# A change to a kernel

A Trainium2 kernel in raw Bass. Each change is traced through the code before it is run; then its result is given, and at the end why.

## The inputs

From the reference program:

~~~python
kernel_name = 'mk_adj_preln_d2_adj_r2_3a23d5'
_drawn_inputs = setup_inputs
def setup_inputs(seed: int=0):
    np.random.seed(seed)
    _w = jnp.asarray
    def _rec_inputs():
        import jax
        import jax.numpy as jnp
        _gk = jax.random.key(seed)
        x = -0.000929 + 1 * jax.random.normal(jax.random.fold_in(_gk, 1), (4096, 128), jnp.float32)
        _a = jax.random.bernoulli(jax.random.fold_in(_gk, 2), 0.00390625, (4096, 4096))
        _a = jnp.logical_or(_a, jnp.eye(4096, dtype=bool))
        _af = _a.astype(jnp.float32)
        adj = _af
        return (x, adj)
    x, adj = _rec_inputs()
    def _L0_gnn_setup():
        import jax, jax.numpy as jnp
        import numpy as np
        N, DIN, DOUT = (4096, 128, 128)
        NEG = -9000000000000000.0
        ALPHA = 0.2
        key = jax.random.key(seed)
        kx, ka, kw, ks, kr = jax.random.split(key, 5)
        X = jax.random.normal(kx, (N, DIN), dtype=jnp.float32)
        A = (jax.random.uniform(ka, (N, N)) < 0.01).astype(jnp.float32)
        A = A.at[jnp.arange(N), jnp.arange(N)].set(1.0)
        lim_w = float(np.sqrt(6.0 / (DIN + DOUT)))
        W = jax.random.uniform(kw, (DOUT, DIN), jnp.float32, -lim_w, lim_w)
        b = jnp.zeros((DOUT,), jnp.float32)
        lim_a = float(np.sqrt(6.0 / (DOUT + 1)))
        a_s = jax.random.uniform(ks, (DOUT, 1), jnp.float32, -lim_a, lim_a)
        a_r = jax.random.uniform(kr, (DOUT, 1), jnp.float32, -lim_a, lim_a)
        return {'X': X, 'A': A, 'W': W, 'b': b, 'a_s': a_s, 'a_r': a_r}
    _L0_gnn_all = _L0_gnn_setup()
    _L0_gnn_in = {k: v for k, v in _L0_gnn_all.items() if k in ('W', 'b', 'a_s', 'a_r')}
    del _L0_gnn_all
    def _L1_gnn_setup():
        import jax, jax.numpy as jnp
        import numpy as np
        N, D = (4096, 128)
        EDGE_PROB = 0.005
        COS_EPS = 1e-08
        key = jax.random.key(seed)
        kx, ka = jax.random.split(key)
        x = jax.random.normal(kx, (N, D), dtype=jnp.float32)
        adj = (jax.random.uniform(ka, (N, N)) < EDGE_PROB).astype(jnp.float32)
        return {'t': jnp.float32(0.0), 'x': x, 'adj': adj, 'alpha': jnp.float32(0.5), 'beta': jnp.float32(1.0)}
    _L1_gnn_all = _L1_gnn_setup()
    _L1_gnn_in = {k: v for k, v in _L1_gnn_all.items() if k in ('t', 'alpha', 'beta')}
    del _L1_gnn_all
    return {'x': x, 'adj': adj, 'L0_gnn_W': _L0_gnn_in['W'], 'L0_gnn_b': _L0_gnn_in['b'], 'L0_gnn_a_s': _L0_gnn_in['a_s'], 'L0_gnn_a_r': _L0_gnn_in['a_r'], 'L1_gnn_t': _L1_gnn_in['t'], 'L1_gnn_alpha': _L1_gnn_in['alpha'], 'L1_gnn_beta': _L1_gnn_in['beta']}
def setup_inputs(seed=0):
    import zlib
    import numpy as np
    out = dict(_drawn_inputs(seed))
    spreads = {'L0_gnn_b': (0.0, 0.1)}
    factors = {}
    for name, (base, spread) in spreads.items():
        noise = np.random.default_rng([zlib.crc32(name.encode()), seed]).standard_normal(out[name].shape)
        drawn = base * np.exp(spread * noise) if base else spread * noise
        out[name] = jnp.asarray(drawn.astype(out[name].dtype))
    for name, factor in factors.items():
        out[name] = (out[name] * factor).astype(out[name].dtype)
    return out
~~~

## The kernel

This version passes the check below. Parts that the changes do not touch are left out, as marked.

~~~python
from contextlib import ExitStack
import concourse.bass as bass
from concourse import mybir
ALU = mybir.AluOpType
ACT = mybir.ActivationFunctionType
F32 = mybir.dt.float32
F16 = mybir.dt.float16
BF16 = mybir.dt.bfloat16
U8 = mybir.dt.uint8
U16 = mybir.dt.uint16
AX = mybir.AxisListType
P = 128
SLOPE = 0.2
LN_EPS = 1e-5
COS_EPS = 1e-8
HN_SCALE = 256.0
DH_SCALE = 1024.0
# ... lines 18 to 23 stand in the diff
    CW = 1024
    C = N // CW
    R = CW // P
    HW = CW // 2
    RH = R // 2
    A = D + 1
    BK = 3
    NT = C * T
    SLOTS = 4
    ASLOTS = 4
    TP = T // 2
    assert D == P and N == C * CW
    assert T * EDGE < 256
    def bank(r):
        return r // BK, (r % BK) * A
    BANKS = [(k, min(BK, R - BK * k)) for k in range((R + BK - 1) // BK)]
    def wait(engine, semaphore, value):
        if not (isinstance(value, int) and value <= 0):
            engine.wait_ge(semaphore, value)
    with ExitStack() as ctx:
        def sb(name, shape, dt=F32):
            return ctx.enter_context(nc.sbuf_tensor(name, shape, dt))
        def sem(name):
            return ctx.enter_context(nc.semaphore(name))
# ... lines 48 to 60 stand in the diff
        bst = sb("bst", [P, R, 6])
        mv = sb("mv", [P, 2, R, 2])
        pow_in = sb("pow_in", [P, 3, T])
        rstd = sb("rstd", [P, T])
        dis = sb("dis", [P, T])
        invn = sb("invn", [P, T])
        half = sb("half", [P, T])
        nmr = sb("nmr", [P, T])
        ssq = sb("ssq", [P, T])
        disd = sb("disd", [P, T])
        vj = sb("vj", [P, T])
        gj = sb("gj", [P, T])
        rden = sb("rden", [P, R])
        sc = sb("sc", [P, 16])
        (C_RMAX, C_RTOP, C_M8R, C_M2R, C_MBS, C_BAS, C_EMA, C_SIG, C_MSIG,
# ... lines 76 to 81 stand in the diff
            return ap.rearrange("p a b -> p (a b)")
        SHIFT = 16
        cb = cbuf[:, SHIFT:SHIFT + N]
        h1 = cbuf[:, SHIFT:SHIFT + N].rearrange("p (t d) -> p t d", d=D)
        hp = cbuf[:, :].bitcast(F16)[:, 0:T * (2 * D + 1)].rearrange("p (t a) -> p t a", a=2 * D + 1)
        late = flat(adj8[:, NT - T:NT, :]).bitcast(F32)
        h0T = late[:, 0:T * D]
# ... lines 89 to 94 stand in the diff
        alpha, beta = wk[:, 3 * P + 2:3 * P + 3], wk[:, 3 * P + 3:3 * P + 4]
# ... lines 96 to 106 stand in the diff
        hparts = wt[:, 1, :].bitcast(F16).rearrange("p (k t d) -> p k t d", k=2, d=D)
        ps = ctx.enter_context(nc.psum_tensor("ps", [P, 8, 512], F32))
        def area(k):
            return flat(ps[:, 2 * k:2 * k + 2, :])
        def first_bank(c):
            return 4 * (c % 2)
# ... lines 113 to 118 stand in the diff
        def buffers(n):
            return 3 if n < (C - 1) * T + THIRD_UNTIL else 2
        def weights(n):
            b = n % buffers(n)
            return wt3 if b == 2 else wt[:, b, :]
        x_loaded = [sem(f"x_loaded{q}") for q in range(C)]
        w_loaded = sem("w_loaded")
        stage_loaded = [sem(f"stage_loaded{s}") for s in range(SLOTS)]
        adj_kept = sem("adj_kept")
        consts_ready = sem("consts_ready")
        pow_asked = sem("pow_asked")
        pow_done = sem("pow_done")
# ... lines 131 to 136 stand in the diff
        h0T_ready = sem("h0T_ready")
        H_psum = sem("H_psum")
        H_kept = sem("H_kept")
        s_psum = sem("s_psum")
        rmax_part = sem("rmax_part")
# ... lines 142 to 145 left out
        vg_ready = sem("vg_ready")
        c_raw = sem("c_raw")
        scal_ready = sem("scal_ready")
        g_ready = sem("g_ready")
        c_ready = sem("c_ready")
        p_ready = sem("p_ready")
        p_used = sem("p_used")
        count_step = sem("count_step")
        degb_ready = sem("degb_ready")
        deg_psum = sem("deg_psum")
# ... lines 156 to 185 left out
        POW_LN0 = [q + 1 for q in range(C)]
        def POW_DIS(c):
            return C + 2 * c + 1
        def POW_LN1(c):
            return C + 2 * c + 2
        POW_NORM = (3 * C + 1, 3 * C + 2)
# ... lines 192 to 199 left out
        H_BANK = (4, 4, 0, 4)
        G_PARTS = [(0, 2), (2, R)] + [(q * R, (q + 1) * R) for q in range(1, C)]
        block = ctx.enter_context(nc.Block())
        @block.sync
        def _(sp):
            sp.dma_start(par_sb, params).then_inc(w_loaded, 16)
            sp.dma_start(wtr[:, 0:D], WT).then_inc(w_loaded, 16)
            for q in range(C):
                sp.dma_start(res[:, q * R:(q + 1) * R, :], xt[:, q * R:(q + 1) * R, :]).then_inc(x_loaded[q], 16)
# ... lines 209 to 220 left out
            for k, (t0, t1) in enumerate(pieces):
                sp.wait_ge(out_ready, k + 1)
                sp.dma_start(ot[:, t0:t1, :], res[:, t0:t1, :]).then_inc(stored, 16)
            sp.wait_ge(stored, 16 * len(pieces))
        @block.gpsimd
        def _(pool):
            pool.memset(ident[:, :], 0.0).then_inc(consts_ready, 1)
            pool.memset(half[:, :], -0.5).then_inc(consts_ready, 1)
            pool.memset(ones[:, :], 1.0).then_inc(consts_ready, 1)
            pool.memset(ones16[:, :], 1.0).then_inc(consts_ready, 1)
            pool.memset(onesb[:, :], 1.0).then_inc(consts_ready, 1)
            pool.memset(hcol[:, :], H_SCALE).then_inc(consts_ready, 1)
# ... lines 233 to 250 stand in the diff
            nc.scalar.activation(col(C_BAS), ps[:, 7, 131:132], ACT.Copy).then_inc(wprod_kept, 1)
            nc.scalar.activation(ws_sb, ps[:, 7, 0:P], ACT.Copy).then_inc(wprod_kept, 1)
            nc.scalar.activation(col(C_EMA), alpha, ACT.Exp, scale=-1.0).then_inc(scal_ready, 1)
            def keep(g, slots=range(SLOTS)):
                for s in slots:
                    act.wait_ge(stage_loaded[s], 16 * g + 16)
                    nc.scalar.activation(adj8[:, g * SLOTS + s, :], stage[:, s, :], ACT.Copy,
                                         scale=EDGE).then_inc(adj_kept, 1)
            def norm0(q):
                act.wait_ge(nmr_ready, q + 1)
                for t in range(q * R, (q + 1) * R):
                    ins = normalize(h0[:, t, :], t)
                ins.then_inc(h0_ready[q], 1)
            def keep_h0T(q):
                act.wait_ge(h0T_psum, q + 1)
                nc.scalar.activation(h0T[:, q * CW:(q + 1) * CW], area(q % 2), ACT.Copy).then_inc(h0T_ready, 1)
# ... lines 267 to 270 left out
            keep(0, (1,))
            keep_h0T(1)
            keep_h0T(2)
            keep(0, (2, 3))
            keep_h0T(3)
            keep(1)
            act.wait_ge(shift_ready, 1)
            def c_exp(q):
# ... lines 279 to 293 stand in the diff
                for r in rows:
                    ins = normalize(h1[:, c * R + r, :], c * R + r)
                if R - 1 in rows:
                    ins.then_inc(h1_ready, 1)
            AHEAD = 5
            with act.Fori(3 * C - 1, GC + AHEAD) as g:
                keep(g)
            act.wait_ge(g_ready, len(G_PARTS))
# ... lines 302 to 306 left out
            keep(C * GC - 1)
            def dis_h(q, rows=range(R)):
                act.wait_ge(pow_done, POW_DIS(q))
                for r in rows:
                    t = q * R + r
                    ins = nc.scalar.activation(dh[:, t, 0, :], h1[:, t, :], ACT.Copy, scale=dis[:, t:t + 1])
                if R - 1 in rows:
                    ins.then_inc(dh_hi, 1)
            def squares(q):
# ... lines 316 to 322 stand in the diff
                ins.then_inc(ssq_ready, 1)
            act.wait_ge(adj_kept, NT)
            for q in range(C - 1):
                dis_h(q)
# ... lines 327 to 329 left out
            def widen(c, hf, g, place=None):
                for s in range(ASLOTS // 2, ASLOTS):
                    slot, used = a16_slot(c, hf, g, s, place)
                    wait(act, a16_used, used)
                    nc.scalar.activation(a16[:, slot, :], adj8[:, c * T + g * ASLOTS + s, hf * HW:(hf + 1) * HW],
                                         ACT.Copy).then_inc(a16_act, 1)
            def make_hn(c, hf):
                for t in range(RH):
                    tile = c * R + hf * RH + t
                    ins = nc.scalar.activation(hn[:, t, :], row(h1, tile), ACT.Copy, scale=invn[:, bass.ds(tile, 1)])
                ins.then_inc(hn_ready, 1)
            def hnT_high(sub, hf):
                act.wait_ge(hnT_psum, sub)
                w = bass.ds((sub - 1) * HW, HW)
                nc.scalar.activation(hnT[:, 0, w], ps[:, 4 + hf, :], ACT.Copy).then_inc(hnT_hi, 1)
            def high_hp(c):
                nc.scalar.activation(hparts[:, 0, :, :], h1[:, bass.ds(c * R, R), :], ACT.Copy,
                                     scale=H_SCALE).then_inc(hp_hi, 1)
# ... lines 348 to 358 left out
            for place, (hf, g) in enumerate(FIRST_GROUPS):
                if place < 2:
                    act.wait_ge(p_used, NT - 1 + place)
# ... lines 362 to 379 left out
            act.wait_ge(pow_done, POW_NORM[1])
# ... lines 381 to 386 left out
            def expo(n, par):
                act.wait_ge(z_ready, n + 1)
                nc.scalar.activation(area(par), area(par), ACT.Exp, bias=col(C_NB),
                                     scale=col(C_BSC)).then_inc(q_ready, 1)
            def y_high(n, par):
                act.wait_ge(y_ready, n + 1)
                wait(act, y_used, n - 1)
                nc.scalar.activation(yp[:, par, 0, :], wt[:, par, :], ACT.Copy,
                                     scale=Y_SCALE).then_inc(yhi_ready, 1)
            act.wait_ge(a16_used, 2 * NT)
# ... lines 397 to 401 left out
            def keep_sums(c):
                wait(act, out_ready, c)
                for k, n in BANKS:
                    if k < len(BANKS) - 1:
                        act.wait_ge(sums_ready, c * (len(BANKS) - 1) + k + 1)
                    else:
                        act.wait_ge(y_used, (c + 1) * T)
                    nc.scalar.activation(fin[:, k * BK:k * BK + n, :], accs(4, k, n), ACT.Copy).then_inc(sums_kept, 1)
# ... lines 410 to 421 left out
            expo(NT - 1, 1)
            y_high(NT - 2, 0)
            y_high(NT - 1, 1)
        @block.tensor
        def _(pe):
            pe.wait_ge(w_loaded, 16 * 2)
            pe.matmul(ps[:, 7, 0:P], w_sb, as_sb, start=True, stop=True)
# ... lines 429 to 437 stand in the diff
                    pe.wait_ge(h0T_ready, q - 1)
                for t in range(R):
                    mm = pe.transpose(area(q % 2)[:, t * P:(t + 1) * P], h0[:, q * R + t, :], ident[:, :])
                mm.then_inc(h0T_psum, 1)
            def project(q):
# ... lines 443 to 448 stand in the diff
                    pe.wait_ge(H_kept, (q + 1) // 2)
                for t in range(R):
                    mm = pe.matmul(acc(H_BANK[q], t, A), h0T[:, (q * R + t) * P:(q * R + t + 1) * P], wtr,
                                   start=True, stop=True)
                mm.then_inc(H_psum, 1)
            def scores(q, parts=range(CW // 512)):
                for f in parts:
                    mm = pe.matmul(ps[:, (0 if q == 0 else 4) + f, :], ws_sb,
# ... lines 457 to 463 stand in the diff
            turn_h0(2)
            project(1)
            turn_h0(3)
            project(2)
            project(3)
            pe.wait_ge(H_kept, 3)
            scores(0, (0,))
            pe.wait_ge(rmax_part, 1)
# ... lines 472 to 488 stand in the diff
                for m in range(k, k + 3):
                    attend(c, m, k0)
# ... lines 491 to 497 stand in the diff
                if c == 0:
                    pe.wait_ge(g_ready, 1)
                    attend(0, 0)
                    scores(1)
                    pe.wait_ge(g_ready, 2)
                    for k in range(1, 4):
                        attend(0, k)
                    for q in range(2, C):
                        pe.wait_ge(g_ready, q + 1)
# ... lines 507 to 509 left out
                    pe.wait_ge(g_ready, len(G_PARTS))
                    done = 4 + 3 * (C - 2)
                else:
                    if c == 1:
                        pe.wait_ge(c_raw, C)
                    else:
# ... lines 516 to 522 stand in the diff
                        attend_three(c, done)
                        done = THIRD_UNTIL // 2
                with pe.Fori(0, (TP - done) // 3) as kk:
                    attend_three(c, done, 3 * kk)
            degrees(C - 1)
            def diffuse(c, hf, t, place=None):
                s = t % ASLOTS
                if place is None:
                    slot, before = s, (2 * c + hf) * (T // 2) + (t - s) // 2
                else:
                    slot, before = (place % 2) * ASLOTS + s, place * (ASLOTS // 2)
                pe.wait_ge(a16_dve if s < ASLOTS // 2 else a16_act, before + s % (ASLOTS // 2) + 1)
                if t % R == 0:
                    pe.wait_ge(dh_lo, t // R + 1)
                for r in range(RH):
                    mm = pe.matmul(ps[:, 2 * hf + r // 2, (r % 2) * 2 * D:(r % 2 + 1) * 2 * D],
                                   a16[:, slot, r * P:(r + 1) * P], dh[:, t, :, :].rearrange("p k d -> p (k d)"),
                                   start=t == 0 and r % 2 == 0, stop=t == T - 1, skip_group_check=True)
                mm.then_inc(a16_used, 1)
            def turn_hn(c, hf):
                pe.wait_ge(hn_ready, 2 * c + hf + 1)
                for t in range(RH):
                    mm = pe.transpose(ps[:, 4 + hf, t * P:(t + 1) * P], hn[:, t, :], ident[:, :])
                mm.then_inc(hnT_psum, 1)
# ... lines 547 to 563 left out
            def cosine(c, t, n, par):
                wait(pe, y_ready, n - 1)
                if isinstance(n, int) and n < 2:
                    pe.wait_ge(d_free[par], C)
                for a, b in ((0, 0), (0, 1), (1, 0)):
                    for f in range(CW // 512):
                        mm = pe.matmul(ps[:, 2 * par + f, :], hnT[:, a, bass.ds(t * P, P)],
                                       hnT[:, b, bass.ds(c * CW + f * 512, 512)],
                                       start=(a, b) == (0, 0), stop=a == 1, skip_group_check=True)
                mm.then_inc(z_ready, 1)
            def weigh(t, n, par, c=None):
                first, last = c is not None and t == 0, c is not None and t == T - 1
                pe.wait_ge(ylo_ready, n + 1)
                for r in range(R):
                    if first and r % BK == 0:
                        wait(pe, sums_kept, ((c - 1) * len(BANKS) + r // BK + 1) if c >= 1 else 0)
                    hi, lo = (yp[:, par, k, r * P:(r + 1) * P] for k in range(2))
                    pe.matmul(acc(4, r, A), hi, hp[:, t, 0:A], start=first and r % BK == 0, stop=False,
                              skip_group_check=True)
                    pe.matmul(acc(4, r, D), hi, hp[:, t, A:A + D], start=False, stop=False, skip_group_check=True)
                    mm = pe.matmul(acc(4, r, A), lo, hp[:, t, 0:A], start=False, stop=False, skip_group_check=True)
                    if last and r % BK == BK - 1:
                        mm.then_inc(sums_ready, 1)
                mm.then_inc(y_used, 1)
            def sum_h1(tiles):
                for t in tiles:
                    pe.matmul(ps[:, 7, 0:A], ones16[:, :], hp[:, t, 0:A], start=(t == 0), stop=False,
                              skip_group_check=True)
                    mm = pe.matmul(ps[:, 7, 0:D], ones16[:, :], hp[:, t, A:A + D], start=False, stop=(t == T - 1),
# ... lines 593 to 620 left out
        def _(dve):
            class Chain:
                def __init__(self, semaphore, base=0):
                    self.semaphore, self.base, self.k = semaphore, base, 0
                def link(self, ins):
                    self.k += 1
                    ins.then_inc(self.semaphore, 1)
                    dve.wait_ge(self.semaphore, self.base + self.k)
            pro = Chain(dve_step)
            def row_stats(c, rows):
                for t in rows:
                    ins = nc.vector.bn_stats(bst[:, t, :], res[:, c * R + t, :])
                pro.link(ins)
            def ask_rstd(c, m=0):
                for t in range(R):
                    ins = nc.vector.bn_aggr(mv[:, m, t, :], bst[:, t, :])
                pro.link(ins)
                nc.vector.tensor_scalar(pow_in[:, 0, c * R:(c + 1) * R], mv[:, m, :, 1], LN_EPS, None,
                                        ALU.add).then_inc(pow_asked, 1)
# ... lines 640 to 642 left out
            def mean_shift(c, answer, m=0):
                dve.wait_ge(pow_done, answer)
                w = slice(c * R, (c + 1) * R)
                nc.vector.scalar_tensor_tensor(out=nmr[:, w], in0=mv[:, m, :, 0], scalar=-1.0, in1=rstd[:, w],
                                               op0=ALU.mult, op1=ALU.mult).then_inc(nmr_ready, 1)
            def center(q, m):
                w = slice(q * R, (q + 1) * R)
                pro.link(nc.vector.tensor_tensor(h0[:, w, :], res[:, w, :],
                                                 mv[:, m, :, 0:1].broadcast_to([P, R, D]), ALU.subtract))
            def norm0(q):
                dve.wait_ge(pow_done, POW_LN0[q])
                w = slice(q * R, (q + 1) * R)
                nc.vector.scalar_tensor_tensor(
                    out=h0[:, w, :], in0=h0[:, w, :], scalar=0.0, in1=rstd[:, w].unsqueeze(2).broadcast_to([P, R, D]),
                    op0=ALU.max, op1=ALU.mult).then_inc(h0_ready[q], 1)
            def keep_H(q):
# ... lines 659 to 667 stand in the diff
            statistics(1, 1)
            mean_shift(0, POW_LN0[0], 0)
            dve.wait_ge(x_loaded[2], 16)
            statistics(2, 0)
            mean_shift(1, POW_LN0[1], 1)
# ... lines 673 to 681 left out
            pro.link(nc.vector.tensor_scalar(col(C_T), col(C_EMA), 1.0, None, ALU.add))
            pro.link(nc.vector.reciprocal(col(C_SIG), col(C_T)))
            nc.vector.tensor_scalar(col(C_MSIG), col(C_SIG), -1.0, -1.0, ALU.mult, ALU.add)
            nc.vector.tensor_scalar(col(C_BSC), beta, 1.0 / HN_SCALE ** 2, None, ALU.mult)
            nc.vector.scalar_tensor_tensor(out=col(C_NB), in0=beta, scalar=-1.0, in1=beta, op0=ALU.mult, op1=ALU.min)
            pro.link(nc.vector.tensor_scalar(col(C_AS), col(C_BAS), -(1 - SLOPE), None, ALU.mult))
            for q in range(1, C - 1):
                keep_H(q)
# ... lines 690 to 702 stand in the diff
            nc.vector.tensor_reduce(sc[0:1, C_RTOP:C_RTOP + 1], ps[0:1, 7, 256:256 + P], AX.X,
                                    ALU.max).then_inc(rmax_one, 1)
            keep_last(*BANKS[1])
            dve.wait_ge(rmax_all, 1)
            nc.vector.tensor_scalar(col(C_M2R), ps[:, 7, 400:401], -SLOPE, None, ALU.mult)
# ... lines 708 to 770 stand in the diff
                for t in rows:
                    t += q * R
                    ins = nc.vector.scalar_tensor_tensor(out=dh[:, t, 1, :], in0=h1[:, t, :], scalar=dis[:, t:t + 1],
                                                         in1=dh[:, t, 0, :], op0=ALU.mult, op1=ALU.subtract)
# ... lines 775 to 797 stand in the diff
                edge_pair(c, 1)
                invert_den(c - 1)
                add_attention(c - 1, low)
                edge_pair(c, 2)
                add_attention(c - 1, high)
# ... lines 803 to 805 left out
                row_stats(c - 1, low)
                edge_pair(c, 4)
                row_stats(c - 1, high)
                edge_pair(c, 5)
                ask_rstd(c - 1)
# ... lines 811 to 824 stand in the diff
                for s in range(ASLOTS // 2):
                    slot, used = a16_slot(c, hf, g, s, place)
                    wait(dve, a16_used, used)
                    nc.vector.tensor_copy(a16[:, slot, :],
                                          adj8[:, c * T + g * ASLOTS + s, hf * HW:(hf + 1) * HW]).then_inc(a16_dve, 1)
            def take_diffusion(chain, c, hf, part):
                dve.wait_ge(a16_used, FIRST_DONE[hf] if isinstance(c, int) and c == 0 else (2 * c + hf + 1) * T)
                for r in range(RH):
                    tile = c * R + hf * RH + r
                    o = (r % 2) * 2 * D + part * D
                    ins = nc.vector.scalar_tensor_tensor(
                        out=row(res, tile), in0=ps[:, 2 * hf + r // 2, o:o + D], scalar=disd[:, bass.ds(tile, 1)],
                        in1=row(res, tile), op0=ALU.mult, op1=ALU.add)
                if part:
                    chain.link(ins)
                else:
                    ins.then_inc(d_free[hf], 1)
            def hnT_low(sub, hf):
                dve.wait_ge(hnT_hi, sub)
                w = bass.ds((sub - 1) * HW, HW)
                nc.vector.tensor_tensor(hnT[:, 1, w], ps[:, 4 + hf, :], hnT[:, 0, w], ALU.subtract).then_inc(hnT_lo, 1)
            def drop_h1(chain, c):
                w = bass.ds(c * R, R)
                chain.link(nc.vector.scalar_tensor_tensor(out=res[:, w, :], in0=h1[:, w, :], scalar=col(C_MSIG),
# ... lines 849 to 854 left out
            def place_hp(c):
# ... lines 856 to 858 left out
                nc.vector.tensor_copy(hp[:, w, A:A + D], hparts[:, 1, :, :]).then_inc(hp_ready, 1)
# ... lines 860 to 875 left out
            def ask_norms(which, w):
                dve.wait_ge(ssq_ready, C - 1 + which)
                nc.vector.tensor_scalar(pow_in[:, 2, w], ssq[:, w], COS_EPS ** 2, 1.0 / HN_SCALE ** 2,
                                        ALU.max, ALU.mult).then_inc(pow_asked, 1)
            for place, (hf, g) in enumerate(FIRST_GROUPS):
                if place < 2:
                    dve.wait_ge(p_used, NT - 1 + place)
# ... lines 883 to 1018 left out
~~~

## The check

Each version is built for the chip and then run in the instruction-level simulator with its race detector on. The run must end, and the outputs must be finite and agree with the reference within bounds. A version can fail by a data race, a semaphore race, a deadlock, NaN or inf, wrong values, a read of memory that it has not written, or a refusal by the build. The simulator fills memory that was never written with NaN and refuses most reads of bytes that still belong to an earlier tile.

## Change 1, to the kernel above

~~~diff
--- before.py
+++ after.py
@@ -18,6 +18,14 @@
 H_SCALE = 64.0
 EDGE = 4.0
 Y_SCALE = 16.0
+U32 = mybir.dt.uint32
+I32 = mybir.dt.int32
+HALVES = 2
+P_SCALE = 32768.0
+G_SCALE = 16384.0
+HIGH_BITS = 0xFFFFE000
+H_MAX = 11.4
+TINY = 1e-30
 def gat_then_cosine_diffusion(nc, x, adjT, WT, params, out):
     N, D = x.shape
     T = N // P
@@ -48,13 +56,13 @@
         adj8 = sb("adj8", [P, NT, CW], U8)
         stage = sb("stage", [P, SLOTS, CW])
         cbuf = sb("cbuf", [P, T * A])
-        gbuf = sb("gbuf", [P, T, A])
+        gbuf = sb("gbuf", [P, T, 2 * A], F16)
         res = sb("res", [P, T, D])
         wt = sb("wt", [P, 2, CW])
         degs = sb("degs", [P, 2, HW], U16)
         degb = sb("degb", [P, CW], BF16)
         ident = sb("ident", [P, P])
-        ones = sb("ones", [1, P])
+        ones = sb("ones", [P, P])
         ones16 = sb("ones16", [P, P], F16)
         onesb = sb("onesb", [P, 2], BF16)
         hcol = sb("hcol", [P, R], F16)
@@ -76,6 +84,8 @@
          C_BSC, C_NB, C_E0, C_AS, C_T) = range(14)
         def col(k):
             return sc[:, k:k + 1]
+        def halves(words):
+            return words.bitcast(F16).rearrange("p (i k) -> p k i", k=HALVES)
         def row(ap, t):
             return ap[:, bass.ds(t, 1), :].squeeze(1)
         def flat(ap):
@@ -89,6 +99,10 @@
         h0 = late[:, T * D:2 * T * D].rearrange("p (t d) -> p t d", d=D)
         wt3 = flat(adj8[:, NT - 4:NT, :]).bitcast(F32)
         wk = flat(adj8[:, NT - T - 4:NT - T, :]).bitcast(F32)
+        wk2 = flat(adj8[:, NT - T - 8:NT - T - 4, :]).bitcast(F32)
+        abs_w, bound, tau, abs_b = (wk2[:, k * P:(k + 1) * P] for k in range(4))
+        H32 = flat(adj8[:, NT - T - 25:NT - T - 8, :]).bitcast(F32)[:, 0:T * A].rearrange("p (t a) -> p t a", a=A)
+        c_high = flat(adj8[:, NT - 8:NT - 4, :]).bitcast(F32)
         par_sb = wk[:, 0:4 * P + 4]
         w_sb, as_sb, bc_sb = wk[:, 0:P], wk[:, P:2 * P], wk[:, 2 * P:3 * P]
         ar_as = wk[:, 3 * P:3 * P + 2]
@@ -96,11 +110,12 @@
         brow = wk[:, 3 * P + 4:4 * P + 5]
         wtr = wk[:, 4 * P + 8:4 * P + 8 + A]
         ws_sb = wk[:, 6 * P:7 * P]
-        adj_pairs = flat(adj8[:, :, :]).bitcast(U16).rearrange("p (n i) -> p n i", i=HW)
+        adj_words = flat(adj8[:, :, :]).bitcast(I32).rearrange("p (n i) -> p n i", i=CW // 4)
+        degw = flat(degs[:, :, :]).bitcast(I32).rearrange("p (k i) -> p k i", k=2)
         dh = flat(stage[:, :, :]).bitcast(F16).rearrange("p (t k d) -> p t k d", k=2, d=D)
         yp = flat(stage[:, 0:2, :]).bitcast(F16).rearrange("p (b k i) -> p b k i", b=2, k=2)
         fin = flat(stage[:, 2:4, :])[:, 0:R * A].rearrange("p (r a) -> p r a", a=A)
-        hnT = flat(gbuf[:, :, :])[:, 0:N].bitcast(F16).rearrange("p (k i) -> p k i", k=2)
+        hnT = flat(gbuf[:, :, :])[:, 0:2 * N].rearrange("p (k i) -> p k i", k=2)
         hn = flat(degs[:, :, :]).bitcast(F32).rearrange("p (t d) -> p t d", d=D)
         tot = degb[:, :].bitcast(F32)[:, 0:A]
         a16 = flat(wt[:, :, :]).bitcast(BF16).rearrange("p (s i) -> p s i", s=2 * ASLOTS)
@@ -113,6 +128,11 @@
         def acc(fb, r, width):
             b, o = bank(r)
             return ps[:, fb + b, o:o + width]
+        cbp = ps[:, :, :].rearrange("p (b k) i -> p k b i", k=4)[:, 3, :, :]
+        def two_banks(ap):
+            return ap.rearrange("p (b i) -> p b i", i=512)
+        def deg_cols(fb):
+            return ps[:, fb + 2, 260:260 + R]
         def accs(fb, k, n):
             return ps[:, fb + k, 0:n * A].rearrange("p (r a) -> p r a", a=A)
         THIRD_UNTIL = 14
@@ -131,6 +151,10 @@
         dve_step = sem("dve_step")
         wprod_ready = sem("wprod_ready")
         wprod_kept = sem("wprod_kept")
+        abs_ready = sem("abs_ready")
+        l1_psum = sem("l1_psum")
+        w_scaled = sem("w_scaled")
+        g_high = sem("g_high")
         nmr_ready = sem("nmr_ready")
         h0_ready = [sem(f"h0_ready{q}") for q in range(C)]
         h0T_psum = sem("h0T_psum")
@@ -233,18 +257,39 @@
             pool.wait_ge(consts_ready, 6)
             pool.affine_select(out=ident[:, :], in_=ident[:, :], compare_op=ALU.not_equal, fill=1.0, base=0,
                                pattern=[[-1, P]], channel_multiplier=1).then_inc(consts_ready, 1)
+            def power(answer, dst, src, w):
+                pool.wait_ge(pow_asked, answer)
+                nc.gpsimd.tensor_tensor(dst[:, w], pow_in[:, src, w], half[:, w], ALU.pow).then_inc(pow_done, 1)
             chunk_cols = [slice(q * R, (q + 1) * R) for q in range(C)]
-            asks = [(rstd, 0, w) for w in chunk_cols]
-            for w in chunk_cols:
-                asks += [(dis, 1, w), (rstd, 0, w)]
-            asks += [(invn, 2, slice(0, T - R)), (invn, 2, chunk_cols[-1])]
-            for k, (dst, src, w) in enumerate(asks):
-                pool.wait_ge(pow_asked, k + 1)
-                nc.gpsimd.tensor_tensor(dst[:, w], pow_in[:, src, w], half[:, w], ALU.pow).then_inc(pow_done, 1)
+            for q in range(C):
+                power(POW_LN0[q], rstd, 0, chunk_cols[q])
+            def count_edges(c, k):
+                m = c * TP + k
+                pool.wait_ge(p_ready, 2 * m + 2)
+                if k == 1:
+                    wait(pool, degb_ready, c)
+                    before = adj_words[:, 2 * m - 2:2 * m, :]
+                else:
+                    pool.wait_ge(count_step, c * (TP - 1) + k - 1)
+                    before = degw
+                nc.gpsimd.tensor_tensor(degw, before, adj_words[:, 2 * m:2 * m + 2, :], ALU.add).then_inc(count_step, 1)
+            for c in range(C):
+                for k in range(1, TP):
+                    count_edges(c, k)
+                    if c >= 1 and k == 3:
+                        power(POW_DIS(c - 1), dis, 1, chunk_cols[c - 1])
+                    if c >= 1 and k == 5:
+                        power(POW_LN1(c - 1), rstd, 0, chunk_cols[c - 1])
+            power(POW_DIS(C - 1), dis, 1, chunk_cols[C - 1])
+            power(POW_LN1(C - 1), rstd, 0, chunk_cols[C - 1])
+            power(POW_NORM[0], invn, 2, slice(0, T - R))
+            power(POW_NORM[1], invn, 2, chunk_cols[C - 1])
         @block.scalar
         def _(act):
             def normalize(dst, t):
                 return nc.scalar.activation(dst, res[:, t, :], ACT.Relu, bias=nmr[:, t:t + 1], scale=rstd[:, t:t + 1])
+            act.wait_ge(w_loaded, 16 * 2)
+            nc.scalar.activation(abs_w, wtr[:, 0:D], ACT.Abs).then_inc(abs_ready, 1)
             act.wait_ge(wprod_ready, 1)
             nc.scalar.activation(wtr[:, D:A], ps[:, 7, 128:129], ACT.Copy).then_inc(wprod_kept, 1)
             nc.scalar.activation(brow[:, D:A], ps[:, 7, 130:131], ACT.Copy).then_inc(wprod_kept, 1)
@@ -279,15 +324,24 @@
                 act.wait_ge(s_psum, q + 1)
                 nc.scalar.activation(cb[:, q * CW:(q + 1) * CW], area(0 if q == 0 else 2), ACT.Exp, bias=col(C_MBS),
                                      scale=-(1 - SLOPE)).then_inc(c_raw, 1)
+            def high_G(part):
+                for t in range(*G_PARTS[part]):
+                    ins = nc.scalar.activation(gbuf[:, t, 0:D], H32[:, t, 0:D], ACT.Copy, scale=gj[:, t:t + 1])
+                ins.then_inc(g_high, 1)
             GC = T // SLOTS
+            nc.scalar.activation(vj[:, :], H32[:, :, D], ACT.Exp, bias=col(C_M8R),
+                                 scale=1 - SLOPE).then_inc(vg_ready, 1)
             c_exp(0)
-            nc.scalar.activation(gj[:, :], gbuf[:, :, D], ACT.Exp, bias=col(C_M2R), scale=SLOPE).then_inc(vg_ready, 1)
-            nc.scalar.activation(vj[:, :], gbuf[:, :, D], ACT.Exp, bias=col(C_M8R),
-                                 scale=1 - SLOPE).then_inc(vg_ready, 1)
+            nc.scalar.activation(gj[:, :], H32[:, :, D], ACT.Exp, bias=col(C_M2R), scale=SLOPE).then_inc(vg_ready, 1)
+            act.wait_ge(vg_ready, 2)
+            high_G(0)
             nc.scalar.activation(col(C_E0), col(C_NB), ACT.Exp).then_inc(scal_ready, 1)
+            high_G(1)
             for q in range(1, C):
-                with act.Fori(3 * q - 1, 3 * q + 2) as g:
+                with act.Fori(3 * q - 1, 3 * q + 1) as g:
                     keep(g)
+                high_G(1 + q)
+                keep(3 * q + 1)
                 c_exp(q)
             def norm1(c, rows=range(R)):
                 act.wait_ge(nmr_ready, 3 + c)
@@ -316,7 +370,7 @@
                 act.wait_ge(h1_ready, q + 1)
                 if q >= 1:
                     act.wait_ge(ssq_ready, q)
-                squared = area(1 if q < C - 1 else 2)
+                squared = flat(ps[:, 1:3, :]) if q < C - 1 else area(2)
                 for t in range(R):
                     ins = nc.scalar.activation(squared[:, t * D:(t + 1) * D], h1[:, q * R + t, :], ACT.Square,
                                                accum_out=ssq[:, q * R + t:q * R + t + 1])
@@ -429,9 +483,11 @@
             pe.matmul(ps[:, 7, 128:129], w_sb, ar_as[:, 0:1], start=True, stop=True)
             pe.matmul(ps[:, 7, 130:132], bc_sb, ar_as, start=True, stop=True).then_inc(wprod_ready, 1)
             pe.wait_ge(consts_ready, 7)
-            def keep_clock(n):
+            pe.wait_ge(abs_ready, 1)
+            pe.matmul(ps[:, 6, 0:D], ones[:, :], abs_w, start=True, stop=True).then_inc(l1_psum, 1)
+            def keep_clock(n, b):
                 for _ in range(n):
-                    pe.matmul(ps[:, 3, 0:P], ones16[:, :], ones16[:, :], start=True, stop=True)
+                    pe.matmul(ps[:, b, 0:P], ones16[:, :], ones16[:, :], start=True, stop=True)
             def turn_h0(q):
                 pe.wait_ge(h0_ready[q], 1)
                 if q >= 2:
@@ -443,6 +499,7 @@
                 pe.wait_ge(h0T_ready, q + 1)
                 if q == 0:
                     pe.wait_ge(wprod_kept, 4)
+                    pe.wait_ge(w_scaled, 1)
                 if q == 2:
                     pe.wait_ge(h0T_ready, C)
                 elif q >= 1:
@@ -457,7 +514,7 @@
                                    h0T[:, q * CW + f * 512:q * CW + (f + 1) * 512], start=True, stop=True)
                 if CW // 512 - 1 in parts:
                     mm.then_inc(s_psum, 1)
-            keep_clock(110)
+            keep_clock(110, 3)
             turn_h0(0)
             project(0)
             turn_h0(1)
@@ -472,17 +529,24 @@
             pe.transpose(ps[0:1, 7, 256:256 + P], col(C_RMAX), ident[:, :]).then_inc(rmax_row, 1)
             scores(0, (1,))
             pe.wait_ge(rmax_one, 1)
-            pe.matmul(ps[:, 7, 400:401], ones[:, :], sc[0:1, C_RTOP:C_RTOP + 1],
+            pe.matmul(ps[:, 7, 400:401], ones[0:1, :], sc[0:1, C_RTOP:C_RTOP + 1],
                       start=True, stop=True).then_inc(rmax_all, 1)
-            keep_clock(70)
+            keep_clock(70, 2)
             def attend(c, k, k0=0):
                 fb = first_bank(c)
                 for t in (2 * k, 2 * k + 1):
                     n = c * T + t
                     pe.wait_ge(p_ready, 2 * k0 + n + 1)
+                    low, high = (halves(weights(n))[:, k, :] for k in range(HALVES))
+                    G = row(gbuf, 2 * k0 + t)
                     for r in range(R):
-                        mm = pe.matmul(acc(fb, r, A), weights(n)[:, r * P:(r + 1) * P], row(gbuf, 2 * k0 + t),
-                                       start=t == 0 and isinstance(k0, int) and r % BK == 0, stop=False,
+                        w = slice(r * P, (r + 1) * P)
+                        pe.matmul(acc(fb, r, A), high[:, w], G[:, 0:A],
+                                  start=t == 0 and isinstance(k0, int) and r % BK == 0, stop=False,
+                                  skip_group_check=True)
+                        pe.matmul(acc(fb, r, A), high[:, w], G[:, A:2 * A], start=False, stop=False,
+                                  skip_group_check=True)
+                        mm = pe.matmul(acc(fb, r, A), low[:, w], G[:, 0:A], start=False, stop=False,
                                        skip_group_check=True)
                     mm.then_inc(p_used, 1)
             def attend_three(c, k, k0=0):
@@ -491,7 +555,7 @@
             def degrees(c):
                 pe.wait_ge(degb_ready, c + 1)
                 for r in range(R):
-                    mm = pe.matmul(ps[:, first_bank(c) + 3, r:r + 1], degb[:, r * P:(r + 1) * P], onesb[:, 0:1],
+                    mm = pe.matmul(deg_cols(first_bank(c))[:, r:r + 1], degb[:, r * P:(r + 1) * P], onesb[:, 0:1],
                                    start=r == 0, stop=r == R - 1, skip_group_check=True)
                 mm.then_inc(deg_psum, 1)
             for c in range(C):
@@ -516,7 +580,7 @@
                         pe.wait_ge(acc_free, c - 1)
                     for k in range(4):
                         attend(c, k)
-                        if k == 1:
+                        if k == 0:
                             degrees(c - 1)
                     done = 4
                     if c == C - 1:
@@ -659,9 +723,21 @@
                 dve.wait_ge(H_psum, q + 1)
                 for k, n in BANKS:
                     t0 = q * R + k * BK
-                    ins = nc.vector.tensor_tensor(gbuf[:, t0:t0 + n, :], accs(H_BANK[q], k, n),
+                    ins = nc.vector.tensor_tensor(H32[:, t0:t0 + n, :], accs(H_BANK[q], k, n),
                                                   brow.unsqueeze(1).broadcast_to([P, n, A]), ALU.add)
                 ins.then_inc(H_kept, 1)
+            dve.wait_ge(w_loaded, 16 * 2)
+            nc.vector.scalar_tensor_tensor(out=abs_b, in0=brow[:, 0:D], scalar=-1.0, in1=brow[:, 0:D],
+                                           op0=ALU.mult, op1=ALU.max)
+            dve.wait_ge(l1_psum, 1)
+            pro.link(nc.vector.scalar_tensor_tensor(out=bound, in0=ps[:, 6, 0:D], scalar=H_MAX, in1=abs_b,
+                                                    op0=ALU.mult, op1=ALU.add))
+            pro.link(nc.vector.tensor_scalar(bound, bound, TINY, None, ALU.max))
+            pro.link(nc.vector.reciprocal(tau, bound))
+            nc.vector.scalar_tensor_tensor(out=brow[:, 0:D], in0=brow[:, 0:D], scalar=G_SCALE, in1=tau,
+                                           op0=ALU.mult, op1=ALU.mult)
+            nc.vector.scalar_tensor_tensor(out=wtr[:, 0:D], in0=wtr[:, 0:D], scalar=G_SCALE, in1=tau,
+                                           op0=ALU.mult, op1=ALU.mult).then_inc(w_scaled, 1)
             dve.wait_ge(x_loaded[0], 16)
             statistics(0, 0)
             dve.wait_ge(x_loaded[1], 16)
@@ -690,13 +766,13 @@
             dve.wait_ge(H_psum, C)
             for k, n in BANKS:
                 t0 = (C - 1) * R + k * BK
-                ins = nc.vector.tensor_tensor(gbuf[:, t0:t0 + n, D], accs(H_BANK[-1], k, n)[:, :, D],
+                ins = nc.vector.tensor_tensor(H32[:, t0:t0 + n, D], accs(H_BANK[-1], k, n)[:, :, D],
                                               brow[:, D:A].broadcast_to([P, n]), ALU.add)
             pro.link(ins)
-            nc.vector.tensor_reduce(col(C_RMAX), gbuf[:, :, D], AX.X, ALU.max).then_inc(rmax_part, 1)
+            nc.vector.tensor_reduce(col(C_RMAX), H32[:, :, D], AX.X, ALU.max).then_inc(rmax_part, 1)
             def keep_last(k, n):
                 t0 = (C - 1) * R + k * BK
-                return nc.vector.tensor_tensor(gbuf[:, t0:t0 + n, 0:D], accs(H_BANK[-1], k, n)[:, :, 0:D],
+                return nc.vector.tensor_tensor(H32[:, t0:t0 + n, 0:D], accs(H_BANK[-1], k, n)[:, :, 0:D],
                                                brow[:, 0:D].unsqueeze(1).broadcast_to([P, n, D]), ALU.add)
             keep_last(*BANKS[0])
             dve.wait_ge(rmax_row, 1)
@@ -708,63 +784,74 @@
             pro.link(nc.vector.tensor_scalar(col(C_M8R), ps[:, 7, 400:401], -(1 - SLOPE), None, ALU.mult))
             nc.vector.tensor_tensor(col(C_MBS), col(C_AS), col(C_M8R), ALU.add).then_inc(shift_ready, 1)
             keep_last(*BANKS[2]).then_inc(H_kept, 1)
-            def scale_H(part):
-                t0, t1 = G_PARTS[part]
-                nc.vector.tensor_tensor(gbuf[:, t0:t1, 0:D], gbuf[:, t0:t1, 0:D],
-                                        gj[:, t0:t1].unsqueeze(2).broadcast_to([P, t1 - t0, D]), ALU.mult)
-                nc.vector.tensor_copy(gbuf[:, t0:t1, D], gj[:, t0:t1]).then_inc(g_ready, 1)
-            def cap_c(q):
+            def weigh_ones():
+                nc.vector.tensor_copy(ones[:, :], bound)
+                pro.link(nc.vector.tensor_scalar(gbuf[:, :, D], gj[:, :], G_SCALE, None, ALU.mult))
+                nc.vector.scalar_tensor_tensor(out=gbuf[:, :, A + D], in0=gj[:, :], scalar=G_SCALE, in1=gbuf[:, :, D],
+                                               op0=ALU.mult, op1=ALU.subtract)
+            def low_G(part):
+                dve.wait_ge(g_high, part + 1)
+                for t in range(*G_PARTS[part]):
+                    ins = nc.vector.scalar_tensor_tensor(out=gbuf[:, t, A:A + D], in0=H32[:, t, 0:D],
+                                                         scalar=gj[:, t:t + 1], in1=gbuf[:, t, 0:D],
+                                                         op0=ALU.mult, op1=ALU.subtract)
+                ins.then_inc(g_ready, 1)
+            def pack(words, high, top):
+                pro.link(nc.vector.tensor_scalar(words, words, top, P_SCALE, ALU.min, ALU.mult))
+                pro.link(nc.vector.tensor_scalar(high.bitcast(U32), words.bitcast(U32), HIGH_BITS, None,
+                                                 ALU.bitwise_and))
+                pro.link(nc.vector.tensor_tensor(halves(words)[:, 0, :], words, high, ALU.subtract))
+                return nc.vector.tensor_copy(halves(words)[:, 1, :], high)
+            def pack_v():
+                dve.wait_ge(vg_ready, 1)
+                pro.link(pack(vj[:, :], disd[:, :], 2.0))
+                pro.link(nc.vector.tensor_scalar(vj[:, :], vj[:, :], 1.0 / EDGE, None, ALU.mult))
+            def pack_c(q):
                 dve.wait_ge(c_raw, q + 1)
-                w = slice(q * CW, (q + 1) * CW)
-                nc.vector.tensor_scalar(cb[:, w], cb[:, w], 1.0, None, ALU.min).then_inc(c_ready, 1)
+                pack(cb[:, q * CW:(q + 1) * CW], c_high, 1.0).then_inc(c_ready, 1)
+            def place_c(q):
+                dve.wait_ge(c_ready, q + 1)
+                pro.link(nc.vector.tensor_scalar(cbp, two_banks(cb[:, q * CW:(q + 1) * CW]), 1.0 / EDGE, None,
+                                                 ALU.mult))
             def edge_weights(c, t, t0=0):
                 n = c * T + t
                 dve.wait_ge(adj_kept, t0 + n + 1)
                 wait(dve, p_used, t0 + n + 1 - buffers(n))
-                nc.vector.scalar_tensor_tensor(out=weights(n), in0=cb[:, c * CW:(c + 1) * CW],
-                                               scalar=vj[:, bass.ds(t0 + t, 1)], in1=row(adj8, t0 + n),
+                nc.vector.scalar_tensor_tensor(out=two_banks(weights(n)), in0=cbp,
+                                               scalar=vj[:, bass.ds(t0 + t, 1)], in1=two_banks(row(adj8, t0 + n)),
                                                op0=ALU.max, op1=ALU.mult).then_inc(p_ready, 1)
-            def count_edges(c, k, k0=0):
-                m = k0 + c * TP + k
-                if isinstance(k0, int) and k == 0:
-                    return
-                if isinstance(k0, int) and k == 1:
-                    wait(dve, degb_ready, c)
-                    before = adj_pairs[:, 2 * m - 2:2 * m, :]
-                else:
-                    dve.wait_ge(count_step, m - 1)
-                    before = degs[:, :, :]
-                nc.vector.tensor_tensor(degs[:, :, :], before, adj_pairs[:, bass.ds(2 * m, 2), :],
-                                        ALU.add).then_inc(count_step, 1)
             def sum_counts(c):
-                dve.wait_ge(count_step, (c + 1) * TP - 1)
+                dve.wait_ge(count_step, (c + 1) * (TP - 1))
                 wait(dve, deg_psum, c)
                 even, odd = (degs[:, k, :].bitcast(U8) for k in range(2))
                 nc.vector.tensor_tensor(degb[:, :], even, odd, ALU.add).then_inc(degb_ready, 1)
-                dve.sem_inc(count_step, 1)
             def edge_pair(c, k, k0=0):
                 edge_weights(c, 2 * k, 2 * k0)
                 edge_weights(c, 2 * k + 1, 2 * k0)
-                count_edges(c, k, k0)
             def edge_pairs(c, done, until=TP):
                 with dve.Fori(0, (until - done) // 3) as kk:
                     for k in range(done, done + 3):
                         edge_pair(c, k, 3 * kk)
             def ask_dis(c):
                 dve.wait_ge(deg_psum, c + 1)
-                nc.vector.tensor_scalar(pow_in[:, 1, c * R:(c + 1) * R], ps[:, first_bank(c) + 3, 0:R], EDGE,
+                nc.vector.tensor_scalar(pow_in[:, 1, c * R:(c + 1) * R], deg_cols(first_bank(c)), EDGE,
                                         1.0 / (EDGE * DH_SCALE ** 2), ALU.max, ALU.mult).then_inc(pow_asked, 1)
             def invert_den(c):
                 dve.wait_ge(p_used, (c + 1) * T)
+                dve.wait_ge(deg_psum, c + 1)
                 for k, n in BANKS:
                     ins = nc.vector.reciprocal(rden[:, k * BK:k * BK + n], accs(first_bank(c), k, n)[:, :, D])
                 pro.link(ins)
             def add_attention(c, rows):
+                fb = first_bank(c)
                 for r in rows:
-                    dst = res[:, c * R + r, :]
-                    ins = nc.vector.scalar_tensor_tensor(out=dst, in0=acc(first_bank(c), r, D), scalar=rden[:, r:r + 1],
-                                                         in1=dst, op0=ALU.mult, op1=ALU.add)
+                    ins = nc.vector.scalar_tensor_tensor(out=acc(fb, r, D), in0=acc(fb, r, D), scalar=rden[:, r:r + 1],
+                                                         in1=ones[:, :], op0=ALU.mult, op1=ALU.mult)
+                pro.link(ins)
                 if R - 1 in rows:
+                    for k, n in BANKS:
+                        w = slice(c * R + k * BK, c * R + k * BK + n)
+                        ins = nc.vector.tensor_tensor(res[:, w, :], accs(fb, k, n)[:, :, 0:D], res[:, w, :], ALU.add)
                     ins.then_inc(acc_free, 1)
             def dis_h_low(q, rows=range(R)):
                 dve.wait_ge(dh_hi, q + 1)
@@ -775,23 +862,25 @@
                 if R - 1 in rows:
                     ins.then_inc(dh_lo, 1)
             low, high = range(R // 2), range(R // 2, R)
-            cap_c(0)
-            dve.wait_ge(c_ready, 1)
+            pack_v()
+            pack_c(0)
+            place_c(0)
+            edge_weights(0, 0)
             dve.wait_ge(vg_ready, 2)
-            edge_weights(0, 0)
-            scale_H(0)
+            weigh_ones()
+            low_G(0)
             edge_weights(0, 1)
-            scale_H(1)
+            low_G(1)
             edge_pair(0, 1)
             edge_pair(0, 2)
             edge_pair(0, 3)
             for k in range(4, 13, 3):
-                scale_H(2 + (k - 4) // 3)
+                low_G(2 + (k - 4) // 3)
                 edge_pairs(0, k, k + 3)
+            pack_c(1)
             edge_pairs(0, 13)
-            cap_c(1)
             for c in range(1, C):
-                dve.wait_ge(c_ready, c + 1)
+                place_c(c)
                 edge_weights(c, 0)
                 sum_counts(c - 1)
                 edge_weights(c, 1)
@@ -811,14 +900,13 @@
                 edge_pair(c, 6)
                 mean_shift(c - 1, POW_LN1(c - 1))
                 if c + 1 < C:
-                    cap_c(c + 1)
+                    pack_c(c + 1)
                     edge_pairs(c, 7)
             edge_pairs(C - 1, THIRD_UNTIL // 2, 13)
             for k in (13, 14):
                 for t in (2 * k, 2 * k + 1):
                     edge_weights(C - 1, t)
                     dis_h_low(0, range(2 * (t - 26), 2 * (t - 25)))
-                count_edges(C - 1, k)
             edge_pair(C - 1, 15)
             sum_counts(C - 1)
             def widen(c, hf, g, place=None):
~~~

### Trace

1. Hunks in order.
   - Constants: G_SCALE, P_SCALE, HIGH_BITS and others.
   - Buffers: `gbuf` becomes F16 [P,T,2A], `ones` becomes [P,P].
   - Views: `halves`; `wk2`, `H32` and `c_high` inside adj8; `adj_words`/`degw` as I32; `hnT` over the new gbuf.
   - PSUM: `cbp` is banks 3 and 7; `deg_cols` is bank fb+2, columns 260:268.
   - Semaphores: abs_ready, l1_psum, w_scaled, g_high.
   - Pool: takes `count_edges`, with `power` calls between.
   - Act: `abs_w`, `high_G`, vj before gj; `squares` moves to banks 1 and 2.
   - PE: an L1 matmul in bank 6, `keep_clock` bank 2, three matmuls per attend row, degrees at k==0.
   - DVE: H32 in place of gbuf, a bound/tau prologue, `pack`, `place_c`, `low_G`, rewritten `add_attention`.

2. Views, with N=4096, T=32, NT=128. `H32` covers tiles 71..87: 17408 B = 4352 floats, and T*A = 4128 fits. `wk2` is tiles 88..91, of which 512 floats of 1024 are used. `c_high` is tiles 120..123, 1024 floats, apart from wt3 (124..127). `hnT` takes 8192 F16 of 8256. Could `keep` overwrite H32 too early? Act keeps groups up to 10 (tile 43) before `act.wait_ge(g_ready, len(G_PARTS))`, and all readers of H32 and `bound` precede the last g_ready. This closes.

3. `c_high` and group 30: `pack_c(3)` runs in c=2 after `mean_shift(1, ...)`. The place of keep(30) is in left-out lines 302-306, so no finding rests on it.

4. Banks 3 and 7: `place_c(0)` writes them. Bank 3 last held turn_h0(3); Act copied it, then h0T_ready, project(3), `dve.wait_ge(H_psum, C)`. Bank 7's last matmul is followed by `dve.wait_ge(rmax_all, 1)`. `keep_clock(70, 2)` no longer touches bank 3, and bank 2 was emptied before `pe.wait_ge(H_kept, 3)`. The edge op has one PSUM input (cbp) and one SBUF input (adj8), which is legal. This closes.

5. Degrees in bank fb+2: the row accumulators of that bank end at column 258. Does `start=r == 0` destroy partial sums? The Trainium skill's PSUM page says `first_mm` clears bits of the whole bank, not data. degrees(c-1) follows every attend of c-1 in PE order, so nothing accumulates there afterwards; the next user starts its own group. DVE reading that bank meanwhile is stopped by the new `dve.wait_ge(deg_psum, c + 1)` in invert_den. This closes.

6. Deadlock around Pool: for c=1, Pool does k=1..3, then waits pow_asked for POW_DIS(0). That needs deg_psum 1, hence degb_ready 1, hence sum_counts(0) with `count_step >= 15`, which Pool reached at the end of c=0. PE runs degrees(0) after attend(1,0), needing only tiles 32 and 33. DVE's edge_weights(1,3), n=35, needs p_used >= 33, the first attend tile. Then POW_LN1(0) needs ask_rstd after pair 5, and Pool waits p_ready for pair 5 only. No cycle. The last chunk gives count_step 60 = 4*15, which matches.

7. Counting: I32 adds on Pool with both inputs and the output I32 are exact by the GPSIMD page, and bytes do not carry since T*EDGE = 128. `wait(pool, degb_ready, c)` orders the reuse of degs. This closes.

8. Packing: HIGH_BITS leaves 10 stored mantissa bits, so the high half fits F16, and the remainder is non-negative. cbp is the packed word over 4 and vj likewise; multiplying by the adjacency byte 4 restores the word, and 0 gives 0. c <= 1 and vj about 1 give 32768, finite in F16. Each step in `pack` is linked before the next reads it, and place_c waits c_ready. This closes.

9. Scaling: h0 is a relu of a layer norm over 128 values, at most about 11.27 < 11.4. H is then within 16384, gj <= 1, and the ones column carries G_SCALE*gj. The quotient times `ones` (now `bound`) restores H. `ones` is overwritten only after l1_psum and rmax_all, both waited on by DVE.

10. high_G(4) reads rows 30 and 31, which keep_last writes after shift_ready. Act first passes c_exp(1), which waits scores(1), which waits g_ready 1, incremented by DVE after keep_last. This closes.

11. The prologue on DVE, line by line. After `dve.wait_ge(w_loaded, 16 * 2)` the first op writes `out=abs_b` and carries no increment. Then comes `dve.wait_ge(l1_psum, 1)`, and then the op with `out=bound` reads `in1=abs_b`. Is this read ordered behind the write? l1_psum is incremented by the PE matmul into bank 6, which waits consts_ready and `abs_ready`; abs_ready comes from Act's `ACT.Abs` on wtr. None of these depends on the DVE op that writes abs_b, so the wait says nothing about its completion.

12. Does queue order on DVE suffice? The Trainium skill's VectorE page warns that the DRAIN does not make a same-engine read-after-write safe without a semaphore, and reports stale tails between consecutive DVE ops. The printed kernel has `Chain.link` for exactly this, and every later step here is linked: bound to clamp, clamp to reciprocal, reciprocal to tau's readers. Only the abs_b to bound edge lacks one. No other DVE op lies between the two, and both touch wk2 columns 3P..4P. The conflict stands in every execution order.

13. Remaining DVE edges: weigh_ones links before reading gbuf column D back. add_attention links both calls before the res adds. row_stats reading res after acc_free may depend on lines 803-805, which are left out. `squares` in banks 1 and 2 follows norm1(2) in Act order, since dis_h(2) reads that result; norm1(2) follows mean_shift(2), after add_attention(2). The wtr rescale is after Act's read (through l1_psum) and before project(0) through w_scaled. These close on the printed lines.

14. Weighing: layout, banks, counts and values hold. The one fault is the unordered write and read of `abs_b` on the Vector queue, present on every schedule and met near the kernel's start. The expected report is a data race on those SBUF bytes. The remaining doubt is whether the detector counts two ops of one in-order engine; the chain of links in the kernel suggests that it does.

Verdict before the run: it fails with a data race (chance of passing: 17 in 100).

### Result

The version failed with a data race.

~~~text
RaceCondition: Single-core race (core 0)
READ(adj8) without proper synchronization with prior op WRITE(adj8) which is DVE instruction #1, but this READ is only synchronized with DVE instructions through #0.
Prior Instruction I-7171 : DVE TensorScalarPtr wait:S[w_loaded]>=32 out=[dt.float32@adj8_set+22912:[[32768, 128], [1, 128]]] in=[dt.float32@adj8_set+23940:[[32768, 128], [1, 128]], -1, dt.float32@adj8_set+23940:[[32768, 128], [1, 128]]] op0=AluOpType.mult reverse0=False op1=AluOpType.max reverse1=False apply_transpose=False is_tensor_scalar_addr=False is_scalar_tensor_tensor=True is_tensor_tensor_scan=False negate_second_output=False 
Current Instruction I-7173 : DVE TensorScalarPtr wait:S[l1_psum]>=1 out=[dt.float32@adj8_set+22656:[[32768, 128], [1, 128]]] in=[dt.float32@ps_set+3072:[[4096, 128], [1, 128]], 11.4, dt.float32@adj8_set+22912:[[32768, 128], [1, 128]]] op0=AluOpType.mult reverse0=False op1=AluOpType.add reverse1=False apply_transpose=False is_tensor_scalar_addr=False is_scalar_tensor_tensor=True is_tensor_tensor_scan=False negate_second_output=False  update:S[dve_step]++1
~~~

## Trying a fix

Steps 11 and 12 found this fault: DVE instruction #1, I-7171, writes `abs_b` at adj8_set+22912 without an increment, and I-7173 reads those bytes after waiting only for l1_psum>=1. The repair has to wait for I-7171's completion; `pro.link` supplies that.

~~~diff
--- before.py
+++ after.py
@@ -728,6 +728,6 @@
                 ins.then_inc(H_kept, 1)
             dve.wait_ge(w_loaded, 16 * 2)
-            nc.vector.scalar_tensor_tensor(out=abs_b, in0=brow[:, 0:D], scalar=-1.0, in1=brow[:, 0:D],
-                                           op0=ALU.mult, op1=ALU.max)
+            pro.link(nc.vector.scalar_tensor_tensor(out=abs_b, in0=brow[:, 0:D], scalar=-1.0, in1=brow[:, 0:D],
+                                                    op0=ALU.mult, op1=ALU.max))
             dve.wait_ge(l1_psum, 1)
             pro.link(nc.vector.scalar_tensor_tensor(out=bound, in0=ps[:, 6, 0:D], scalar=H_MAX, in1=abs_b,
~~~

The link increments dve_step on the write of `abs_b` and makes DVE wait for it before `bound` is computed, so the read is ordered. It shifts every later count of `pro` by one, which is harmless if later chains likely start from `pro.k`. A hidden fault remains possible: `place_c` rewrites `cbp` behind the last edge reads without a wait on them, and `squares` now uses bank 1, near left-out lines. Chance of passing: 66 in 100.

The patched version failed with a data race.

~~~text
RaceCondition: Single-core race (core 0)
WRITE(ps) without proper synchronization with prior op READ(ps) which is DVE instruction #187, but this WRITE is only synchronized with DVE instructions through #184.
Prior Instruction I-7503 : DVE TensorScalarPtr wait:S[p_used]>=29 out=[dt.float32@wt_set+1024:[[2048, 128], [1, 1024]]] in=[dt.float32@ps_set+1536:[[4096, 128], [2048, 2], [1, 512]], dt.float32@vj_set+31:[[32, 128], [1, 1]], dt.uint8@adj8_set+31744:[[131072, 128], [1, 1024]]] op0=AluOpType.max reverse0=False op1=AluOpType.mult reverse1=False apply_transpose=False is_tensor_scalar_addr=False is_scalar_tensor_tensor=True is_tensor_tensor_scan=False negate_second_output=False  update:S[p_ready]++1
[cut]
~~~

### A second try, on top of the first

The first fault is gone, and another that it hid now shows. The message is cut before the writer, but its prior operation, DVE instruction #187, waits p_used>=29, takes `vj` column 31 and tile 31 (offset 31744 over 1024), and reads `cbp` from ps_set+1536. The next printed PSUM write on DVE is `place_c(1)`. Its c_ready wait covers DVE's work only through `pack_c(1)`, issued before `edge_pairs(0, 13)`. The three-buffer rule lets tile 31 start after p_used>=29, which covers tile 28: three instructions earlier, #184. So the added `place_c` overwrites bank 3 and 7 with tiles 29 to 31 uncounted. The repair must wait for every reader of the previous chunk: q * T increments of p_ready. Inside `place_c` one line serves all chunks.

~~~diff
--- before.py
+++ after.py
@@ -812,4 +812,5 @@
             def place_c(q):
                 dve.wait_ge(c_ready, q + 1)
+                wait(dve, p_ready, q * T)
                 pro.link(nc.vector.tensor_scalar(cbp, two_banks(cb[:, q * CW:(q + 1) * CW]), 1.0 / EDGE, None,
                                                  ALU.mult))
~~~

Each `edge_weights` adds one to p_ready, and all q * T of the earlier chunks are issued before `place_c(q)`, so the count is reachable: 32, 64, 96. Every read of `cbp` then ends before its rewrite, and the zero count of chunk 0 is skipped. No new cycle arises, since the wait counts only DVE's own earlier `edge_weights`. Remaining doubts are `squares` in bank 1 against the first diffusion, and the place of `keep(30)`, both resting on left-out lines. Chance of passing: 70 in 100.

The patched version passed the check.

The run confirms both orders in the simulator (not run on a chip): the link before the read of `abs_b`, and the count before `cbp` is rewritten. It cures the faults and keeps the change. It gives up any overlap of `place_c(q)` with the last `edge_weights` of the chunk before. The doubts on `squares` and `keep(30)` rested on left-out lines; the check reported no race there. Whether any later chain counts `dve_step` after the shift by one also stands in left-out lines; the check reported no fault from it. No other place to mend shows.

## Why change 1 failed

The deciding rule is that DVE program order does not order a read after a write. The first run's message enforces it, and the Trainium skill's VectorE page states it: the DRAIN does not make a same-engine read-after-write safe. Before the change `abs_b` did not exist, and `Chain.link` guarded steps of this kind. A chip could read a stale `abs_b` if `l1_psum` were already met. How often is not run.

The second fault falls under the check's companion rule: a write by DVE also needs a wait for, or an explicit drain after, DVE's own earlier reads of its bytes. Before the change `edge_weights` read each chunk's own columns of `cb`, so no next chunk overwrote them. The change put all chunks into one `cbp`. That a chip meets this second conflict is not shown by the runs.

The trace in hindsight. Steps 11 and 12 decided the first result, with the reported pair and cause. Step 2 miscounts: before `act.wait_ge(g_ready, len(G_PARTS))` Act also runs `act.Fori(3 * C - 1, GC + AHEAD)`, groups 11 and 12, so it keeps up to tile 51, not 43. Its closure holds, since `wk2` and `H32` start at tile 71 or later.

The first result settles step 14's doubt: the detector does count two ops of the one Vector queue. The run after the first patch shows "The one fault" in step 14 to be false. Step 4 tested only `place_c(0)` and then closed; `place_c(c)` for c = 1 to 3 rewrites `cbp` after `edge_weights` of the chunk before has read it, and neither step 4 nor step 13 examined that order. The patched version passes with both orders supplied. Steps 3 and 13 left points resting on left-out lines; the passing run reported no race there.

To carry over. When dependent Vector ops are added, check for each operand that a wait before its reader depends on its writer or on a later compute op of the writer's queue, or that an explicit drain stands between the two ops; a wait on another engine's semaphore between the two ops does not order them unless the increment it counts comes after one of these. When a buffer that was separate for each chunk becomes one shared buffer, check also that each rewrite waits for the last readers, even on the same engine.
